# A change to a kernel

A Trainium2 kernel in Tile for eight cores. Each change is traced through the code before it is run; then its result is given, and at the end why.

## The inputs

From the reference program:

~~~python
kernel_name = 'mk_adj_resnorm_d2_adj_256_4a4ca0'
~~~

The reference program's inputs, by name, type and shape, before any split over the cores:

~~~text
x: bfloat16 [64, 256, 256]
adj: bfloat16 [64, 256, 256]
L0_gnn_W: bfloat16 [256, 256]
L0_gnn_b: bfloat16 [256]
L0_gnn_alpha: bfloat16 [1]
L1_gnn_w_se: bfloat16 [3, 256]
L1_gnn_b_se: bfloat16 [3]
L1_gnn_conv1_w: bfloat16 [256, 256, 1]
L1_gnn_bn1_g: bfloat16 [256]
L1_gnn_bn1_b: bfloat16 [256]
L1_gnn_bn1_m: bfloat16 [256]
L1_gnn_bn1_v: bfloat16 [256]
L1_gnn_conv2_w: bfloat16 [256, 256, 17]
L1_gnn_bn2_g: bfloat16 [256]
L1_gnn_bn2_b: bfloat16 [256]
L1_gnn_bn2_m: bfloat16 [256]
L1_gnn_bn2_v: bfloat16 [256]
L1_gnn_w_msg: bfloat16 [256, 256]
L1_gnn_b_msg: bfloat16 [256]
L1_gnn_w_ih: bfloat16 [768, 512]
L1_gnn_b_ih: bfloat16 [768]
L1_gnn_w_hh: bfloat16 [768, 256]
L1_gnn_b_hh: bfloat16 [768]
~~~

## The kernel

This version passes the check below.

~~~python
from concourse import mybir
import concourse.bass as bass
from concourse.masks import make_identity
BF = mybir.dt.bfloat16
F32 = mybir.dt.float32
ALU = mybir.AluOpType
ACT = mybir.ActivationFunctionType
AX = mybir.AxisListType
def input_shard_spec():
    ax = ("core_a", "core_b", "hbm")
    return {"x": (ax, None, None), "adj": (ax, None, None)}
def kernel(tc, ins, outs):
    nc = tc.nc
    V, S, G, T = nc.vector, nc.scalar, nc.gpsimd, nc.tensor
    out = outs[0]
    NB = 8
    from contextlib import ExitStack
    with ExitStack() as es:
        cp = es.enter_context(tc.tile_pool(name="const", bufs=1))
        bp = es.enter_context(tc.tile_pool(name="big", bufs=1))
        op = es.enter_context(tc.tile_pool(name="over", bufs=1))
        wp = es.enter_context(tc.tile_pool(name="wqp", bufs=1))
        sh = es.enter_context(tc.tile_pool(name="shared", bufs=1))
        wk = es.enter_context(tc.tile_pool(name="work", bufs=2))
        sp = es.enter_context(tc.tile_pool(name="small", bufs=3))
        ps = es.enter_context(tc.tile_pool(name="ps", bufs=4, space=bass.MemoryType.PSUM))
        pc = es.enter_context(tc.tile_pool(name="pc", bufs=2, space=bass.MemoryType.PSUM))
        pst = es.enter_context(tc.tile_pool(name="pst", bufs=2, space=bass.MemoryType.PSUM))
        def pbank(shape):
            return ps.tile(shape, F32, name="pb", tag="pb")
        def cbank(shape):
            return pc.tile(shape, F32, name="pc", tag="pc")
        def pbt(shape):
            return pst.tile(shape, BF, name="pt", tag="pt")
        x_sb = op.tile([128, 16, 256], BF, name="x_sb", offset=0)
        adj_sb = op.tile([128, 16, 256], BF, name="adj_sb", offset=8192)
        def load_pair(g):
            for eng, dst, src in ((nc.sync, adj_sb, ins["adj"]), (nc.scalar, x_sb, ins["x"])):
                eng.dma_start(
                    out=dst[:, 4 * g : 4 * g + 4, :].rearrange("p (b t) m -> p b (t m)", t=2),
                    in_=src[2 * g : 2 * g + 2].rearrange("b (p t) m -> p b (t m)", t=2),
                )
        load_pair(0)
        W_raw = sh.tile([128, 2, 256], BF, name="W_raw", offset=0)
        w1_raw = sh.tile([128, 2, 256], BF, name="w1_raw", offset=1024)
        wm_raw = sh.tile([128, 2, 256], BF, name="wm_raw", offset=2048)
        whh_raw = sh.tile([128, 6, 256], BF, name="whh_raw", offset=3072)
        wih_raw = sh.tile([128, 6, 512], BF, name="wih_raw", offset=6144)
        w2_raw = sh.tile([128, 2, 256, 17], BF, name="w2_raw", offset=12288)
        al_b = cp.tile([128, 1], BF, name="al_b")
        nc.sync.dma_start(out=al_b[:], in_=ins["L0_gnn_alpha"][:].partition_broadcast(128))
        nc.sync.dma_start(out=W_raw[:], in_=ins["L0_gnn_W"].rearrange("(c p) f -> p c f", p=128))
        b_bc = cp.tile([128, 256], BF, name="b_bc")
        nc.scalar.dma_start(out=b_bc[:], in_=ins["L0_gnn_b"][:].partition_broadcast(128))
        load_pair(1)
        load_pair(2)
        nc.sync.dma_start(out=wm_raw[:], in_=ins["L1_gnn_w_msg"].rearrange("(c p) f -> p c f", p=128))
        nc.sync.dma_start(out=w1_raw[:], in_=ins["L1_gnn_conv1_w"].rearrange("(c p) f o -> p c (f o)", p=128))
        ident = cp.tile([128, 128], BF, name="ident")
        make_identity(nc, ident[:])
        ones_r = cp.tile([1, 128], BF, name="ones_r")
        V.memset(ones_r[:], 1.0)
        ones_c = cp.tile([128, 1], BF, name="ones_c")
        V.memset(ones_c[:], 1.0)
        mhalf = cp.tile([128, 4], F32, name="mhalf")
        V.memset(mhalf[:], -0.5)
        vrow = cp.tile([32, 128], BF, name="vrow")
        V.memset(vrow[:], 0.0)
        w2v = ins["L1_gnn_conv2_w"].rearrange("(c p) f k -> p c f k", p=128)
        nc.sync.dma_start(
            out=adj_sb[:, 12:16, :].rearrange("p (b t) m -> p b (t m)", t=2),
            in_=ins["adj"][6:8].rearrange("b (p t) m -> p b (t m)", t=2),
        )
        nc.sync.dma_start(
            out=x_sb[:, 12:16, :].rearrange("p (b t) m -> p b (t m)", t=2),
            in_=ins["x"][6:8].rearrange("b (p t) m -> p b (t m)", t=2),
        )
        vo = {}
        r0 = 0
        for nm, c in (
            ("bn1_g", 2),
            ("bn2_g", 2),
            ("bn1_b", 2),
            ("bn2_b", 2),
            ("bn1_m", 2),
            ("bn2_m", 2),
            ("bn1_v", 2),
            ("bn2_v", 2),
            ("b_ih", 6),
            ("b_hh", 6),
        ):
            nc.sync.dma_start(out=vrow[r0 : r0 + c, :], in_=ins["L1_gnn_" + nm].rearrange("(c p) -> c p", p=128))
            vo[nm] = r0
            r0 += c
        wse_raw = cp.tile([3, 256], BF, name="wse_raw")
        nc.sync.dma_start(out=wse_raw[:], in_=ins["L1_gnn_w_se"][:, :])
        bm_row = cp.tile([1, 259], BF, name="bm_row")
        nc.sync.dma_start(out=bm_row[:, 0:256], in_=ins["L1_gnn_b_msg"][:].unsqueeze(0))
        nc.sync.dma_start(out=bm_row[:, 256:259], in_=ins["L1_gnn_b_se"][:].unsqueeze(0))
        for ic in range(2):
            nc.sync.dma_start(
                out=w2_raw[:, :, ic * 128 : ic * 128 + 128, :], in_=w2v[:, :, ic * 128 : ic * 128 + 128, :]
            )
        nc.sync.dma_start(out=whh_raw[:], in_=ins["L1_gnn_w_hh"].rearrange("(c p) f -> p c f", p=128))
        nc.sync.dma_start(out=wih_raw[:], in_=ins["L1_gnn_w_ih"].rearrange("(c p) f -> p c f", p=128))
        al = cp.tile([128, 1], F32, name="al")
        V.tensor_scalar(al[:], al_b[:], 1e-10, None, ALU.max)
        adjT = bp.tile([128, NB, 2, 256], BF, name="adjT")
        x1T = bp.tile([128, 2, NB, 256], BF, name="x1T")
        hP = bp.tile([128, 2, 2, NB, 2, 68], BF, name="hP")
        msg = bp.tile([128, 16, 256], BF, name="msg")
        nmpT = op.tile([128, NB, 2, 256], BF, name="nmpT", offset=0)
        cvT = op.tile([128, NB, 2, 256], BF, name="cvT", offset=8192)
        hPz = hP[:].rearrange("p i e b t c -> p (i e b t) c")
        G.memset(hPz[:, :, 0:2], 0.0)
        G.memset(hPz[:, :, 66:68], 0.0)
        FL = [cp.tile([128, 2, 4, 32], BF, name="FL%d" % g) for g in range(2)]
        FR = [cp.tile([128, 2, 4, 32], BF, name="FR%d" % g) for g in range(2)]
        for g in range(2):
            G.memset(FL[g][:], 0.0)
            G.memset(FR[g][:], 0.0)
            G.memset(FL[g][:, :, :, 14:16], 1.0)
            G.memset(FR[g][:, :, :, 12:14], 1.0)
        def wtrans(raw, oc_n, ic_n, nm, eng):
            t = cp.tile([128, ic_n, oc_n * 128], BF, name=nm)
            step = 2 if oc_n == 2 else 1
            for i0 in range(0, ic_n, step):
                p = pbt([128, step, oc_n * 128])
                for i in range(step):
                    ic = i0 + i
                    for oc in range(oc_n):
                        T.transpose(p[:, i, oc * 128 : oc * 128 + 128], raw[:, oc, ic * 128 : ic * 128 + 128], ident[:])
                if eng is S:
                    S.copy(out=t[:, i0 : i0 + step, :], in_=p[:])
                else:
                    V.tensor_copy(out=t[:, i0 : i0 + step, :], in_=p[:])
            return t
        deg = cp.tile([128, 16], F32, name="deg")
        dinv = cp.tile([128, 16], F32, name="dinv")
        sqd = cp.tile([128, 16], F32, name="sqd")
        asq = cp.tile([128, 16], F32, name="asq")
        def col(t, j):
            return t[:, j : j + 1]
        st = {}
        def l0_t(g):
            pt = pbt([128, 2, 2, 256])
            for b in range(2):
                for mc in range(2):
                    for c in range(2):
                        src = adj_sb[:, 4 * g + 2 * b + c, :].rearrange("p (m t) -> p t m", t=2)[:, mc]
                        T.transpose(pt[:, b, mc, c * 128 : c * 128 + 128], src, ident[:])
            st[g] = dict(pt=pt)
        def l0_deg(g):
            sl = slice(4 * g, 4 * g + 4)
            d0 = sp.tile([128, 4], F32, name="d0")
            if g == 0:
                V.tensor_reduce(out=d0[:], in_=adj_sb[:, 0:4, :], axis=AX.X, op=ALU.add)
            else:
                for j in range(4):
                    junk = wk.tile([128, 256], BF, name="junk")
                    S.activation(junk[:], adj_sb[:, 4 * g + j, :], ACT.Copy, accum_out=d0[:, j : j + 1])
            st["d0", g] = d0
        def l0_inv(g):
            sl = slice(4 * g, 4 * g + 4)
            d0 = st["d0", g]
            V.scalar_tensor_tensor(deg[:, sl], d0[:], 0.0, d0[:], ALU.is_equal, ALU.add)
            G.tensor_tensor(dinv[:, sl], deg[:, sl], mhalf[:], ALU.pow)
        def l0_sq(g):
            sl = slice(4 * g, 4 * g + 4)
            V.tensor_tensor(sqd[:, sl], deg[:, sl], dinv[:, sl], ALU.mult)
            V.tensor_scalar(asq[:, sl], sqd[:, sl], al[:], None, ALU.mult)
        def l0_a(g):
            sl = slice(4 * g, 4 * g + 4)
            pt = st[g]["pt"]
            aD = wk.tile([128, 4, 128], BF, name="aD", bufs=3)
            dS = wk.tile([128, 4, 128], BF, name="dS", bufs=3)
            for j in (2, 3, 0, 1):
                jj = 4 * g + j
                b, c = divmod(j, 2)
                if b:
                    V.tensor_scalar(adjT[:, 2 * g + b, c, :], pt[:, b, c, :], col(dinv, jj), None, ALU.mult)
                else:
                    S.activation(adjT[:, 2 * g + b, c, :], pt[:, b, c, :], ACT.Copy, scale=col(dinv, jj))
            for j in range(4):
                jj = 4 * g + j
                b, c = divmod(j, 2)
                V.scalar_tensor_tensor(
                    aD[:, j, :],
                    ident[:],
                    col(asq, jj),
                    adjT[:, 2 * g + b, c, c * 128 : c * 128 + 128],
                    ALU.mult,
                    ALU.add,
                )
                G.tensor_scalar(dS[:, j, :], ident[:], col(sqd, jj), None, ALU.mult)
            st[g].update(aD=aD, dS=dS)
        def l0_xb(g):
            sl = slice(4 * g, 4 * g + 4)
            xb = wk.tile([128, 4, 256], BF, name="xb")
            V.tensor_tensor(xb[:], x_sb[:, sl, :], b_bc[:].unsqueeze(1).broadcast_to((128, 4, 256)), ALU.add)
            st[g]["xb"] = xb
        def l0_b(g):
            s = st[g]
            hTs = []
            for b in range(2):
                p = pbank([128, 2, 256])
                for fc in range(2):
                    for nb in range(2):
                        for mc in range(2):
                            rhs = (
                                s["aD"][:, 2 * b + mc, :]
                                if mc == nb
                                else adjT[:, 2 * g + b, mc, nb * 128 : nb * 128 + 128]
                            )
                            T.matmul(
                                p[:, fc, nb * 128 : nb * 128 + 128],
                                lhsT=x_sb[:, 4 * g + 2 * b + mc, fc * 128 : fc * 128 + 128],
                                rhs=rhs,
                                start=mc == 0,
                                stop=mc == 1,
                            )
                hT = wk.tile([128, 2, 256], BF, name="hT%d" % b)
                S.copy(out=hT[:], in_=p[:])
                hTs.append(hT)
            s["hTs"] = hTs
        def l0_c(g):
            s = st[g]
            hTs = s["hTs"]
            mv = sp.tile([128, 4, 2], F32, name="mv")
            pys = []
            for b in range(2):
                p = pbank([128, 2, 256])
                for c in range(2):
                    for fc in range(2):
                        T.matmul(
                            p[:, c, :],
                            lhsT=hTs[b][:, fc, c * 128 : c * 128 + 128],
                            rhs=WT[:, fc, :],
                            start=fc == 0,
                            stop=False,
                        )
                    T.matmul(
                        p[:, c, :],
                        lhsT=s["dS"][:, 2 * b + c, :],
                        rhs=s["xb"][:, 2 * b + c, :],
                        start=False,
                        stop=True,
                    )
                for c in range(2):
                    bs = sp.tile([128, 6], F32, name="bs")
                    V.bn_stats(out=bs[:], in_=p[:, c, :])
                    V.bn_aggr(out=mv[:, 2 * b + c, :], in_=bs[:])
                pys.append(p)
            s["mv"], s["pys"] = mv, pys
        def l0_ln(g):
            s = st[g]
            mv, pys = s["mv"], s["pys"]
            rstd = sp.tile([128, 4], F32, name="rstd")
            V.scalar_tensor_tensor(rstd[:], deg[:, 4 * g : 4 * g + 4], 1e-5, mv[:, :, 1], ALU.mult, ALU.add)
            G.tensor_tensor(rstd[:], rstd[:], mhalf[:], ALU.pow)
            nmr = sp.tile([128, 4], F32, name="nmr")
            V.scalar_tensor_tensor(nmr[:], mv[:, :, 0], -1.0, rstd[:], ALU.mult, ALU.mult)
            x1 = wk.tile([128, 4, 256], BF, name="x1")
            for j in range(4):
                S.activation(
                    x1[:, j, :], pys[j // 2][:, j % 2, :], ACT.Identity, bias=nmr[:, j : j + 1], scale=rstd[:, j : j + 1]
                )
            s["x1"] = x1
        def l0_d(g):
            x1 = st[g]["x1"]
            pt = pbt([128, 2, 2, 256])
            for dc in range(2):
                for j in range(4):
                    T.transpose(
                        pt[:, dc, j // 2, (j % 2) * 128 : (j % 2) * 128 + 128], x1[:, j, dc * 128 : dc * 128 + 128], ident[:]
                    )
            V.tensor_copy(out=x1T[:, :, 2 * g : 2 * g + 2, :], in_=pt[:])
        def msgs(g):
            for j in range(4):
                b, c = 2 * g + j // 2, j % 2
                p = pbank([128, 256])
                for dc in range(2):
                    T.matmul(
                        p[:],
                        lhsT=x1T[:, dc, b, c * 128 : c * 128 + 128],
                        rhs=wmT[:, dc, 0:256],
                        start=dc == 0,
                        stop=False,
                    )
                T.matmul(p[:], lhsT=ones_r[:], rhs=bm_row[:, 0:256], start=False, stop=True)
                V.tensor_scalar(msg[:, 2 * b + c, :], p[:], 0.0, col(sqd, 2 * b + c), ALU.max, ALU.mult)
        def conv1(g):
            for oc in range(2):
                p = pbank([128, 4, 64, 2])
                for ic in range(2):
                    T.matmul(
                        p[:],
                        lhsT=w1T[:, ic, oc * 128 : oc * 128 + 128],
                        rhs=x1T[:, ic, 2 * g : 2 * g + 2, :],
                        start=ic == 0,
                        stop=ic == 1,
                    )
                S.activation(
                    hP[:, oc, :, 2 * g : 2 * g + 2, :, 2:66].rearrange("p e b t c -> p (b t) c e"),
                    p[:],
                    ACT.Relu,
                    bias=t1[:, oc : oc + 1],
                    scale=s1[:, oc : oc + 1],
                )
        def adj_s(q4):
            b0 = 4 * q4
            p = pbank([128, 2, 4, 3])
            for q in range(4):
                for c in range(2):
                    for dc in range(2):
                        T.matmul(
                            p[:, c, q, :],
                            lhsT=x1T[:, dc, b0 + q, c * 128 : c * 128 + 128],
                            rhs=wmT[:, dc, 256:259],
                            start=dc == 0,
                            stop=False,
                        )
                    T.matmul(p[:, c, q, :], lhsT=ones_r[:], rhs=bm_row[:, 256:259], start=False, stop=True)
            st["s", q4] = p
        def adj_feat(q4):
            p = st["s", q4]
            L, R = FL[q4], FR[q4]
            s = sp.tile([128, 2, 4, 3], F32, name="s")
            sq = sp.tile([128, 2, 4, 3], F32, name="sq")
            nsq = sp.tile([128, 2, 4, 1], F32, name="nsq")
            V.tensor_copy(out=s[:], in_=p[:])
            V.tensor_copy(out=R[:, :, :, 0:3], in_=s[:])
            V.tensor_tensor(R[:, :, :, 3:6], s[:], R[:, :, :, 0:3], ALU.subtract)
            V.tensor_copy(out=R[:, :, :, 6:12], in_=R[:, :, :, 0:6])
            for i in range(2):
                V.tensor_scalar(L[:, :, :, 3 * i : 3 * i + 3], R[:, :, :, 0:3], 2.0, None, ALU.mult)
                V.tensor_scalar(L[:, :, :, 6 + 3 * i : 9 + 3 * i], R[:, :, :, 3:6], 2.0, None, ALU.mult)
            V.tensor_tensor(sq[:], s[:], s[:], ALU.mult)
            V.tensor_reduce(out=nsq[:], in_=sq[:], axis=AX.X, op=ALU.add, negate=True)
            V.tensor_copy(out=L[:, :, :, 12:13], in_=nsq[:])
            V.tensor_tensor(L[:, :, :, 13:14], nsq[:], L[:, :, :, 12:13], ALU.subtract)
            V.tensor_copy(out=R[:, :, :, 14:16], in_=L[:, :, :, 12:14])
        def adj_tr(q4):
            L, R = FL[q4], FR[q4]
            pt = pbt([128, 2, 2, 128])
            for i, F in enumerate((L, R)):
                for c in range(2):
                    T.transpose(pt[:, i, c, :], F[:, c, :, :].rearrange("p b f -> p (b f)"), ident[:])
            FT = wk.tile([128, 2, 2, 128], BF, name="FT")
            V.tensor_copy(out=FT[:], in_=pt[:])
            st["FT", q4] = FT
        def adj_g(q4, qs):
            FT = st["FT", q4]
            pg = {q: pbank([128, 2, 256]) for q in qs}
            for mc in range(2):
                for q in qs:
                    rs = slice(32 * q, 32 * q + 32)
                    T.matmul(
                        pg[q][:, mc, :],
                        lhsT=FT[rs, 0, mc, :],
                        rhs=FT[rs, 1, :, :],
                        start=True,
                        stop=True,
                        tile_position=(32 * q, 0),
                    )
            for q in qs:
                A = wk.tile([128, 2, 256], BF, name="A")
                S.activation(A[:], pg[q][:], ACT.Exp)
                V.tensor_tensor(A[:], A[:], adjT[:, 4 * q4 + q, :, :], ALU.mult)
                st["A", 4 * q4 + q] = A
        def adj_n(q4, qs):
            for q in qs:
                bb = 4 * q4 + q
                A = st["A", bb]
                p = pbank([128, 2, 256])
                for dc in range(2):
                    for mc in range(2):
                        T.matmul(
                            p[:, dc, :],
                            lhsT=msg[:, 2 * bb + mc, dc * 128 : dc * 128 + 128],
                            rhs=A[:, mc, :],
                            start=mc == 0,
                            stop=mc == 1,
                        )
                S.copy(out=nmpT[:, bb, :, :], in_=p[:])
        wq = wp.tile([128, 2, 37, 256], BF, name="wq", offset=0)
        T0, T2, T1, T3, S02, S13, S01, S23, SA = 0, 5, 9, 13, 17, 21, 25, 29, 33
        pos = {}
        for ph, base in ((0, T0), (2, T2), (1, T1), (3, T3)):
            for i, k in enumerate(range(ph, 17, 4)):
                pos[k] = base + i
        def conv2_weights(ph):
            for n, k in enumerate(range(ph, 17, 4)):
                p = cbank([128, 2, 256])
                for ic in range(2):
                    for oc in range(2):
                        T.matmul(
                            p[:, ic, oc * 128 : oc * 128 + 128],
                            lhsT=w2_raw[:, oc, ic * 128 : ic * 128 + 128, k],
                            rhs=dg2[:, oc, :],
                            start=True,
                            stop=True,
                        )
                if n % 3 == 1:
                    V.tensor_copy(out=wq[:, :, pos[k], :], in_=p[:])
                else:
                    S.copy(out=wq[:, :, pos[k], :], in_=p[:])
        def wsum(d, a, b):
            V.tensor_tensor(wq[:, :, d : d + 4, :], wq[:, :, a : a + 4, :], wq[:, :, b : b + 4, :], ALU.add)
        def taps(base, n5):
            return [base, base + 1, base + 2, base + 3] + ([T0 + 4] if n5 else [])
        def conv2(q4):
            b0 = 4 * q4
            def P(i, sh_=0, n=68):
                return hP[:, :, i // 2, b0 : b0 + 4, i % 2, sh_ : sh_ + n]
            def lt(nm, n):
                return wk.tile([128, 2, 4, 68], BF, name=nm, tag=nm, bufs=1)
            def sub(nm, a, b, n):
                t = lt(nm, n)
                V.tensor_tensor(t[:, :, :, 0:n], a, b, ALU.subtract)
                return t
            L22 = hP[:, :, 1, b0 : b0 + 4, 1, :]
            E1 = sub("E1", P(2), P(3), 68)
            F1 = sub("F1", P(0, 1, 67), P(3, 0, 67), 67)
            L21 = sub("L21", P(1), P(3), 68)
            L23 = sub("L23", P(1, 1, 67), P(3, 0, 67), 67)
            E0 = sub("E0", P(0), P(1), 68)
            F0 = sub("F0", P(2), P(1), 68)
            L11 = sub("L11", E0[:], E1[:], 68)
            L13 = sub("L13", E0[:, :, :, 1:68], E1[:, :, :, 0:67], 67)
            L31 = sub("L31", F0[:, :, :, 0:67], F1[:, :, :, 0:67], 67)
            L33 = sub("L33", F0[:, :, :, 1:68], F1[:, :, :, 0:67], 67)
            def leaf(p, src, tp, oc, stop=True):
                n = 2 * len(tp)
                i = 0
                for ic in range(2):
                    for t, w in enumerate(tp):
                        T.matmul(
                            p,
                            lhsT=wq[:, ic, w, oc * 128 : oc * 128 + 128],
                            rhs=src[:, ic, :, t : t + 64],
                            start=i == 0,
                            stop=stop and i == n - 1,
                        )
                        i += 1
            for oc in range(2):
                pa = cbank([128, 4, 64])
                leaf(pa[:], L22, taps(SA, True), oc)
                m22 = wk.tile([128, 256], BF, name="m22")
                S.copy(out=m22[:], in_=pa[:].rearrange("p b c -> p (b c)"))
                pe = cbank([128, 2, 4, 64])
                leaf(pe[:, 0], E1, taps(S02, True), oc)
                leaf(pe[:, 1], F1, taps(S13, False), oc)
                ex = wk.tile([128, 2, 256], BF, name="ex")
                S.copy(out=ex[:], in_=pe[:].rearrange("p k b c -> p k (b c)"))
                pf = cbank([128, 2, 4, 64])
                leaf(pf[:, 0], L21, taps(S01, True), oc)
                leaf(pf[:, 1], L23, taps(S23, False), oc)
                e2 = wk.tile([128, 2, 256], BF, name="e2")
                S.copy(out=e2[:], in_=pf[:].rearrange("p k b c -> p k (b c)"))
                pq = wk.tile([128, 2, 256], BF, name="pq")
                V.tensor_tensor(pq[:], ex[:], m22[:].unsqueeze(1).broadcast_to((128, 2, 256)), ALU.add)
                rr = wk.tile([128, 2, 2, 256], BF, name="rr")
                for e in range(2):
                    V.tensor_tensor(
                        rr[:, e], pq[:], e2[:, e : e + 1, :].broadcast_to((128, 2, 256)), ALU.add
                    )
                    V.tensor_tensor(
                        rr[:, e].rearrange("p k (b c) -> p k b c", b=4),
                        rr[:, e].rearrange("p k (b c) -> p k b c", b=4),
                        x1T[:, oc, b0 : b0 + 4, :].rearrange("p b (k c e) -> p e k b c", e=2, k=2)[:, e],
                        ALU.add,
                    )
                for e in range(2):
                    po = cbank([128, 2, 4, 64])
                    for k in range(2):
                        src, base, n5 = (((L11, T0, True), (L31, T1, False)), ((L13, T2, False), (L33, T3, False)))[e][k]
                        tp = taps(base, False) + ([T0 + 4] if n5 else [])
                        leaf(po[:, k], src, tp, oc, stop=False)
                        T.matmul(
                            po[:, k].rearrange("p b c -> p (b c)"), lhsT=ident[:], rhs=rr[:, e, k, :], start=False, stop=True
                        )
                    S.activation(
                        cvT[:, b0 : b0 + 4, oc, :].rearrange("p b (k c e) -> p e k b c", e=2, k=2)[:, e],
                        po[:],
                        ACT.Relu,
                        bias=t2[:, oc : oc + 1],
                    )
        def gru(b0, nb):
            bs = slice(b0, b0 + nb)
            src_i = [cvT[:, bs, 0, :], cvT[:, bs, 1, :], nmpT[:, bs, 0, :], nmpT[:, bs, 1, :]]
            src_h = [x1T[:, 0, bs, :], x1T[:, 1, bs, :]]
            def gt(nm):
                return wk.tile([128, nb, 256], BF, name="%s%d" % (nm, b0), tag=nm, padded_shape=[128, 2, 256])
            yT = wk.tile([128, 2, nb, 256], BF, name="yT%d" % b0, tag="yT", padded_shape=[128, 2, 2, 256])
            for dc in range(2):
                def gate(gi, use_i, use_h, bank, stop=True):
                    p = bank([128, nb, 256])
                    o = gi * 256 + dc * 128
                    ops = []
                    if use_h:
                        ops += [(whhT[:, i, o : o + 128], src_h[i]) for i in range(2)]
                    if use_i:
                        ops += [(wihT[:, i, o : o + 128], src_i[i]) for i in (2, 3, 0, 1)]
                    for j, (l, r) in enumerate(ops):
                        T.matmul(p[:], lhsT=l, rhs=r, start=j == 0, stop=stop and j == len(ops) - 1)
                    return p
                pr = gate(0, True, True, pbank)
                r = gt("r")
                S.activation(r[:], pr[:], ACT.Sigmoid, bias=brz[:, dc : dc + 1])
                ph = gate(2, False, True, pbank)
                t = gt("t")
                V.scalar_tensor_tensor(t[:], ph[:], bhn[:, dc : dc + 1], r[:], ALU.add, ALU.mult)
                pn = gate(2, True, False, cbank, stop=False)
                pz = gate(1, True, True, cbank)
                z = gt("z")
                S.activation(z[:], pz[:], ACT.Sigmoid, bias=brz[:, 2 + dc : 3 + dc])
                T.matmul(pn[:], lhsT=ident[:], rhs=t[:], start=False, stop=True)
                n = gt("n")
                S.activation(n[:], pn[:], ACT.Tanh, bias=bin_[:, dc : dc + 1])
                xx = x1T[:, dc, bs, :]
                d = gt("d")
                V.tensor_tensor(d[:], xx, n[:], ALU.subtract)
                V.tensor_tensor(d[:], z[:], d[:], ALU.mult)
                f = gt("f")
                V.tensor_tensor(f[:], xx, n[:], ALU.add)
                V.tensor_tensor(yT[:, dc, :, :], f[:], d[:], ALU.add)
            return yT
        ov = out.rearrange("(r b) (p t) f -> b p r (t f)", r=8, t=2)
        def finish(cc, recv, every, b0, nb, yT):
            nj = 2 * nb
            ob = wk.tile([128, nj, 256], BF, name="ob%d" % b0, tag="ob", padded_shape=[128, 4, 256])
            pt = pst.tile([128, nj, 256], BF, name="pt", tag="pt", padded_shape=[128, 4, 256])
            mv = sp.tile([128, 4, 2], F32, name="mv2")
            for j in range(nj):
                for dc in range(2):
                    T.transpose(
                        pt[:, j, dc * 128 : dc * 128 + 128],
                        yT[:, dc, j // 2, (j % 2) * 128 : (j % 2) * 128 + 128],
                        ident[:],
                    )
                bs = sp.tile([128, 6], F32, name="bs2")
                V.bn_stats(out=bs[:], in_=pt[:, j, :])
                V.bn_aggr(out=mv[:, j, :], in_=bs[:])
            rstd = sp.tile([128, 4], F32, name="rstd2")
            V.tensor_scalar(rstd[:, 0:nj], mv[:, 0:nj, 1], 1e-5, None, ALU.add)
            G.tensor_tensor(rstd[:, 0:nj], rstd[:, 0:nj], mhalf[:, 0:nj], ALU.pow)
            for j in range(nj):
                V.tensor_scalar(
                    ob[:, j, :], pt[:, j, :], mv[:, j, 0:1], rstd[:, j : j + 1], ALU.subtract, ALU.mult
                )
            ev = every[:].rearrange("p r c f -> p r (c f)")
            inc = cc.remote_dma_broadcast_einops(
                ev, ob[:].rearrange("p c f -> p (c f)"), remote_sem=recv, repeat="R p f -> S p R f"
            )
            cc.wait_inc(recv, inc, acquire=[ev])
            for b in range(nb):
                nc.sync.dma_start(
                    out=ov[b0 + b], in_=every[:, :, 2 * b : 2 * b + 2, :].rearrange("p r t f -> p r (t f)")
                )
        with tc.manual_schedule(
            engines={
                mybir.EngineType.PE,
                mybir.EngineType.Activation,
                mybir.EngineType.DVE,
                mybir.EngineType.Pool,
            }
        ):
            l0_deg(0)
            l0_t(0)
            l0_inv(0)
            l0_sq(0)
            l0_a(0)
            WT = wtrans(W_raw, 2, 2, "WT", V)
            l0_xb(0)
            l0_b(0)
            l0_t(1)
            l0_deg(1)
            l0_inv(1)
            l0_sq(1)
            l0_a(1)
            l0_c(0)
            l0_b(1)
            l0_deg(2)
            l0_inv(2)
            l0_t(2)
            l0_xb(1)
            l0_ln(0)
            l0_sq(2)
            l0_c(1)
        wmT = cp.tile([128, 2, 259], BF, name="wmT")
        p = pbt([128, 2, 260])
        for ic in range(2):
            for oc in range(2):
                T.transpose(p[:, ic, oc * 128 : oc * 128 + 128], wm_raw[:, oc, ic * 128 : ic * 128 + 128], ident[:])
            T.transpose(p[:, ic, 256:259], wse_raw[:, ic * 128 : ic * 128 + 128], ident[:3, :3])
        S.copy(out=wmT[:], in_=p[:, :, 0:259])
        w1T = wtrans(w1_raw, 2, 2, "w1T", S)
        l0_d(0)
        l0_a(2)
        l0_xb(2)
        l0_ln(1)
        l0_deg(3)
        pt = pbt([128, 32])
        T.transpose(pt[:], vrow[:], ident[:32, :32])
        cv = cp.tile([128, 32], F32, name="cv")
        V.tensor_copy(out=cv[:], in_=pt[:])
        s12 = cp.tile([128, 4], F32, name="s12")
        t12 = cp.tile([128, 4], F32, name="t12")
        V.tensor_scalar(s12[:], cv[:, vo["bn1_v"] : vo["bn1_v"] + 4], 1e-5, None, ALU.add)
        G.tensor_tensor(s12[:], s12[:], mhalf[:], ALU.pow)
        V.tensor_tensor(s12[:], s12[:], cv[:, vo["bn1_g"] : vo["bn1_g"] + 4], ALU.mult)
        V.tensor_tensor(t12[:], s12[:], cv[:, vo["bn1_m"] : vo["bn1_m"] + 4], ALU.mult)
        V.tensor_tensor(t12[:], cv[:, vo["bn1_b"] : vo["bn1_b"] + 4], t12[:], ALU.subtract)
        s1, s2, t1, t2 = s12[:, 0:2], s12[:, 2:4], t12[:, 0:2], t12[:, 2:4]
        brz = cp.tile([128, 4], F32, name="brz")
        V.tensor_tensor(brz[:], cv[:, vo["b_ih"] : vo["b_ih"] + 4], cv[:, vo["b_hh"] : vo["b_hh"] + 4], ALU.add)
        bin_ = cv[:, vo["b_ih"] + 4 : vo["b_ih"] + 6]
        bhn = cv[:, vo["b_hh"] + 4 : vo["b_hh"] + 6]
        dg2 = cp.tile([128, 2, 128], BF, name="dg2")
        for c in range(2):
            V.tensor_scalar(dg2[:, c, :], ident[:], s2[:, c : c + 1], None, ALU.mult)
        l0_b(2)
        l0_inv(3)
        msgs(0)
        l0_t(3)
        l0_sq(3)
        conv1(0)
        l0_c(2)
        l0_d(1)
        l0_a(3)
        l0_xb(3)
        l0_ln(2)
        conv2_weights(2)
        l0_b(3)
        msgs(1)
        conv1(1)
        l0_c(3)
        adj_s(0)
        conv2_weights(3)
        l0_d(2)
        adj_feat(0)
        l0_ln(3)
        wsum(S23, T2, T3)
        msgs(2)
        adj_tr(0)
        conv1(2)
        conv2_weights(0)
        wsum(S02, T0, T2)
        l0_d(3)
        adj_g(0, (0, 1))
        conv2_weights(1)
        adj_s(1)
        wsum(S01, T0, T1)
        adj_feat(1)
        adj_n(0, (0, 1))
        msgs(3)
        adj_g(0, (2, 3))
        conv1(3)
        wsum(SA, S01, S23)
        wsum(S13, T1, T3)
        adj_n(0, (2, 3))
        adj_tr(1)
        for qs in ((0, 1), (2, 3)):
            adj_g(1, qs)
            adj_n(1, qs)
        whhT = wtrans(whh_raw, 6, 2, "whhT", S)
        wihT = wtrans(wih_raw, 6, 4, "wihT", S)
        ev = [sh.tile([128, 8, 4, 256], BF, name="every%d" % i, offset=16384 * i) for i in range(2)]
        evs = [e[:].rearrange("p r c f -> p r (c f)") for e in ev]
        with tc.collective(replica_groups=[list(range(8))], shared_outs=evs, sems=2) as cc:
            conv2(0)
            finish(cc, cc.sems[0], ev[0], 0, 2, gru(0, 2))
            finish(cc, cc.sems[1], ev[1], 2, 2, gru(2, 2))
        conv2(1)
        ev = [wp.tile([128, 8, 2, 256], BF, name="every%d" % (4 + i), offset=8192 * i) for i in range(4)]
        evs = [e[:].rearrange("p r c f -> p r (c f)") for e in ev]
        with tc.collective(replica_groups=[list(range(8))], shared_outs=evs, sems=4) as cc:
            for i in range(4):
                finish(cc, cc.sems[i], ev[i], 4 + i, 1, gru(4 + i, 1))
~~~

## The check

Each version is built for the chip and then run in the instruction-level simulator with its race detector on. The run must end, and the outputs must be finite and agree with the reference within bounds. A version can fail by a data race, a semaphore race, a deadlock, NaN or inf, wrong values, a read of memory that it has not written, or a refusal by the build. The simulator fills memory that was never written with NaN and refuses most reads of bytes that still belong to an earlier tile. Tile gives a tile its slot at its first write; tiles of one tag take their slots in the order in which the code first writes them, while other ready work may be reordered; a deadlock over slots is found when the kernel is built.

## Change 1, to the kernel above

~~~diff
--- before.py
+++ after.py
@@ -1,5 +1,6 @@
 from concourse import mybir
 import concourse.bass as bass
+from concourse.libnrt import CoreAddress, get_dma_mask_from_physical, logical_to_physical_core_id
 from concourse.masks import make_identity
 BF = mybir.dt.bfloat16
 F32 = mybir.dt.float32
@@ -9,6 +10,9 @@
 def input_shard_spec():
     ax = ("core_a", "core_b", "hbm")
     return {"x": (ax, None, None), "adj": (ax, None, None)}
+def chip_cores(arm):
+    first = arm.logical - arm.logical % 8
+    return [logical_to_physical_core_id(first + r, arm.node_id_4, trn_type="TRN2") for r in range(8)]
 def kernel(tc, ins, outs):
     nc = tc.nc
     V, S, G, T = nc.vector, nc.scalar, nc.gpsimd, nc.tensor
@@ -32,6 +36,7 @@
             return pc.tile(shape, F32, name="pc", tag="pc")
         def pbt(shape):
             return pst.tile(shape, BF, name="pt", tag="pt")
+        pid = nc.sync.partition_id()
         x_sb = op.tile([128, 16, 256], BF, name="x_sb", offset=0)
         adj_sb = op.tile([128, 16, 256], BF, name="adj_sb", offset=8192)
         def load_pair(g):
@@ -527,7 +532,7 @@
                 V.tensor_tensor(yT[:, dc, :, :], f[:], d[:], ALU.add)
             return yT
         ov = out.rearrange("(r b) (p t) f -> b p r (t f)", r=8, t=2)
-        def finish(cc, recv, every, b0, nb, yT):
+        def finish(cc, recv, every, b0, nb, yT, p2p=False):
             nj = 2 * nb
             ob = wk.tile([128, nj, 256], BF, name="ob%d" % b0, tag="ob", padded_shape=[128, 4, 256])
             pt = pst.tile([128, nj, 256], BF, name="pt", tag="pt", padded_shape=[128, 4, 256])
@@ -550,14 +555,36 @@
                     ob[:, j, :], pt[:, j, :], mv[:, j, 0:1], rstd[:, j : j + 1], ALU.subtract, ALU.mult
                 )
             ev = every[:].rearrange("p r c f -> p r (c f)")
-            inc = cc.remote_dma_broadcast_einops(
-                ev, ob[:].rearrange("p c f -> p (c f)"), remote_sem=recv, repeat="R p f -> S p R f"
-            )
-            cc.wait_inc(recv, inc, acquire=[ev])
-            for b in range(nb):
-                nc.sync.dma_start(
-                    out=ov[b0 + b], in_=every[:, :, 2 * b : 2 * b + 2, :].rearrange("p r t f -> p r (t f)")
-                )
+            obf = ob[:].rearrange("p c f -> p (c f)")
+            if not p2p:
+                inc = cc.remote_dma_broadcast_einops(ev, obf, remote_sem=recv, repeat="R p f -> S p R f")
+                cc.wait_inc(recv, inc, acquire=[ev])
+            else:
+                for arm in tc.SwitchCoreId([mybir.EngineType.Pool]):
+                    phys = chip_cores(arm)
+                    masks = [get_dma_mask_from_physical(c, phys[0]) for c in phys]
+                    me = arm.logical % 8
+                    to = CoreAddress.from_physical(phys[0])
+                    cc.remote_dma(
+                        ev[:, me, :],
+                        obf,
+                        remote_sem=recv,
+                        pid=to.pnc,
+                        routing_id=to.rid,
+                        dma_engine_mask=masks[me],
+                    )
+                    if me == 0:
+                        cc.wait_inc(recv, sum(bin(m).count("1") for m in masks), acquire=[ev])
+            def store():
+                for b in range(nb):
+                    nc.sync.dma_start(
+                        out=ov[b0 + b], in_=every[:, :, 2 * b : 2 * b + 2, :].rearrange("p r t f -> p r (t f)")
+                    )
+            if p2p:
+                with tc.If(pid == 0):
+                    store()
+            else:
+                store()
         with tc.manual_schedule(
             engines={
                 mybir.EngineType.PE,
@@ -676,5 +703,8 @@
         ev = [wp.tile([128, 8, 2, 256], BF, name="every%d" % (4 + i), offset=8192 * i) for i in range(4)]
         evs = [e[:].rearrange("p r c f -> p r (c f)") for e in ev]
         with tc.collective(replica_groups=[list(range(8))], shared_outs=evs, sems=4) as cc:
+            ys = [gru(4, 1)]
             for i in range(4):
-                finish(cc, cc.sems[i], ev[i], 4 + i, 1, gru(4 + i, 1))
+                if i < 3:
+                    ys.append(gru(5 + i, 1))
+                finish(cc, cc.sems[i], ev[i], 4 + i, 1, ys[i], True)
~~~

### Trace

1. The diff, in order.
 - An import of `CoreAddress`, `get_dma_mask_from_physical` and `logical_to_physical_core_id`.
 - `chip_cores(arm)`: a list of 8 physical core ids.
 - `pid = nc.sync.partition_id()`: a value on the SP queue, taken before the loads.
 - `finish` gains `p2p=False`. Its broadcast and `wait_inc` move under `not p2p`. The other branch has a `tc.SwitchCoreId` on Pool, each arm with one `remote_dma` from `ob` to `ev[:, me, :]`, and a `wait_inc` under `me == 0`.
 - The stores move into `store()`, under `tc.If(pid == 0)` when `p2p` is set.
 - The last loop issues `gru(5 + i, 1)` ahead of `finish(i)`, passing `True`. It touches tags `yT`, `r`, `t`, `z`, `n`, `d`, `f`, `ob`, PSUM tags `pb`, `pc`, `pt`, and semaphores `cc.sems[0..3]`.

2. First collective. Its two calls `finish(cc, cc.sems[0], ev[0], 0, 2, gru(0, 2))` and its twin leave `p2p` False. `obf` is the same access pattern the broadcast had inline. The broadcast, the wait and two stores per call follow in the old order. This half is unchanged in effect.

3. Order of `yT`. Tag `yT` sits in `wk`, so it has 2 slots. `ys = [gru(4, 1)]` takes one slot and trip i=0 takes the other with `gru(5, 1)`. `finish` then transposes `ys[0]`. On trip i=1, `gru(6, 1)` needs the slot of `ys[0]`, whose last readers are those transposes, already written in the code. On trip i=2, `gru(7, 1)` needs the slot of `ys[1]`, whose readers came in `finish(1)`. Trip i=3 adds no gru, and `ys[3]` exists. The question of a third live `yT` closes: at each first write the slot's last readers are earlier in code order.

4. Other tags in that order. In one `gru`, each `dc` writes one each of `r`, `t`, `z`, `n`, `d`, `f`, all consumed within the same `dc`, so two slots suffice. PSUM per `dc`: `pr` and `ph` from four `pb` slots; `pn` and `pz` from two `pc` slots. `pn` stays open until `T.matmul(pn[:], lhsT=ident[:], rhs=t[:], start=False, stop=True)`, and `pz` needs only the other slot. On the next `dc`, `pn` takes a slot that the Sigmoid of `pz` or the Tanh frees. `pt` is used only by `finish`, one per call with two slots. No cycle appears. The open `pn` group and `pz` are separate bank-padded tiles, so `pz`'s first matmul, which clears written-bits over its own bank as the Trainium skill's PSUM page says, leaves `pn` alone.

5. Shapes of the send. `ob` is `[128, 2, 256]` with `nb` = 1, flattened to `[128, 512]`. `every` is `[128, 8, 2, 256]`, so `ev` is `[128, 8, 512]` and `ev[:, me, :]` is `[128, 512]`. Sizes match. Both are SBUF and bf16. Core me=0 writes row 0, me=3 row 3, me=7 row 7: eight disjoint rows on core 0, so no two senders touch the same bytes.

6. Destination memory. The `every4..7` tiles lie at offsets 0, 8192, 16384 and 24576 of `wp`, each 8192 bytes. They cover 32768 of the 37888 bytes per partition of `wq`. The last readers of `wq` are the matmuls of `conv2(1)`, on every core. Could a fast core write into core 0 while core 0 still reads `wq`? The sends are in `tc.collective(..., shared_outs=evs, sems=4)`, which still declares the same four tiles and whose ready signals peers wait for. The declaration names `ev` as memory that peers write, and it precedes every send, so nothing printed removes this gate.

7. The semaphore count. Each sender uses `masks[me]`, with `masks[c]` computed from source `phys[c]` to destination `phys[0]`. Core 0 waits for `sum(bin(m).count("1") for m in masks)`. The Trainium skill's DMA page says a completion is counted by participating engines, each posting a +1 ordered after its data, and that only the full count means all landed. If a send posts one increment per engine in its mask, the target is exactly the sum of eight sends. Can a partial set meet it? All eight contributions are needed, each `recv` serves one `finish`, and i selects a different semaphore. A later send cannot fill in for an earlier one. How `remote_dma` counts under a mask is not in the printed lines; the argument and the sum are built from the same masks.

8. The arms. `me = arm.logical % 8` and `first = arm.logical - arm.logical % 8`, so in the arms of the eight cores `first` is 0 and `phys[0]` is logical core 0. Core 0 also sends to itself with `masks[0]`, which the sum includes. Its arm issues the send before its wait, so the wait cannot block its own contribution. Cores 1 to 7 wait for nothing on `recv`, and nothing increments theirs. No cycle: senders need the cores' ready state, core 0's included, which precedes its waits.

9. Pool ordering. The `wait_inc` for trip 0 may stand on Pool ahead of `G.tensor_tensor(rstd[:, 0:nj], ...)` for trip 1. Does that hang? Core 0's wait on `sems[0]` needs only trip-0 sends from all cores, and no trip-0 send needs core 0's trip-1 work. It is slower, but not circular.

10. Reuse of `ob`. Tag `ob` has two slots. Trip 2 overwrites the slot sent in trip 0. On core 0 the receive wait covers its own send; on cores 1 to 7 there is no receive wait. The send is an accessor of `ob`, and the tile's release depends on all accessors, so the V write of trip 2 waits on the send. The sender-side completion is inside `remote_dma`; no printed line bypasses it.

11. The stores. `with tc.If(pid == 0)` reads an SP value, and the stores are on `nc.sync`, the same engine. Core 0's stores read `every[:, :, 0:2, :]`, acquired by `acquire=[ev]`. All eight rows are written by then. Cores 1 to 7 skip the stores, so they never read an `every` that nobody wrote on them.

12. Coverage of the output. `ov` has `r=8`, so one core's stores for `b0 + b` = 4..7 cover all eight shards. Core 0 thus writes all of rows b = 0..7. Cores 1 to 7 write only b = 0..3. If their copies of `out` are compared too, b = 4..7 would be unwritten there. Whether they are compared is not shown; the printed lines leave core 0's output complete.

13. Forecast. The slot order closes in steps 3 and 4, the destination rows in step 5, and the wait total in step 7. The riskiest new access is the SP read of `every` on core 0 after eight separate senders; `cc.wait_inc(recv, sum(...), acquire=[ev])` closes it. What remains is the skipped output on the other cores and the unprinted increment rule of a masked send. Neither is shown to fail, so a pass is the likelier result.

Verdict before the run: it passes the check (chance of passing: 66 in 100).

### Result

The version passed the check.

## Why change 1 passed

A near version read memory that it had not written, or went out of bounds:

~~~text
concourse.bass_interp.WorkerFailure: Worker process crashed during simulation: 2 (exit code 1), 3 (exit code 1), 5 (exit code 1), 6 (exit code 1), 7 (exit code 1), 8 (exit code 1)
Worker 2 raised RuntimeError: Attempt to read data for sbuf tensor every4_1809 (id: 215) accessed memory that's potentially conflicting with
- wq_205 (line 390, id: 38)
(The other workers' errors are in this exception's `raised`, and on stderr.)
~~~

From that version to this one:

~~~diff
--- before.py
+++ after.py
@@ -37,4 +37,5 @@
         def pbt(shape):
             return pst.tile(shape, BF, name="pt", tag="pt")
+        pid = nc.sync.partition_id()
         x_sb = op.tile([128, 16, 256], BF, name="x_sb", offset=0)
         adj_sb = op.tile([128, 16, 256], BF, name="adj_sb", offset=8192)
@@ -575,8 +576,14 @@
                     if me == 0:
                         cc.wait_inc(recv, sum(bin(m).count("1") for m in masks), acquire=[ev])
-            for b in range(nb):
-                nc.sync.dma_start(
-                    out=ov[b0 + b], in_=every[:, :, 2 * b : 2 * b + 2, :].rearrange("p r t f -> p r (t f)")
-                )
+            def store():
+                for b in range(nb):
+                    nc.sync.dma_start(
+                        out=ov[b0 + b], in_=every[:, :, 2 * b : 2 * b + 2, :].rearrange("p r t f -> p r (t f)")
+                    )
+            if p2p:
+                with tc.If(pid == 0):
+                    store()
+            else:
+                store()
         with tc.manual_schedule(
             engines={
~~~

The easiest place to break was the read of `every` by the stores. Only the core with `me == 0` receives the peer sends and declares their count with `cc.wait_inc(recv, ..., acquire=[ev])`. On the other seven cores no one writes the `every4..7` tiles, whose bytes at offsets 0 to 32767 of `wp` still belong to `wq`.

The near version issued `nc.sync.dma_start(out=ov[b0 + b], in_=every[...])` on every core. Its message names exactly that pair: a read of `every4_1809` against `wq_205`, raised on worker 2. The crash list has workers 2, 3, 5, 6, 7 and 8; only worker 2's error is printed, so a like cause on the others is likely.

Here `with tc.If(pid == 0): store()` keeps those cores from reading. On core 0 the acquire makes the stores wait for all eight senders' increments, a total built from the same masks that the sends use. The eight destination rows `ev[:, me, :]` are disjoint, and each `finish` has its own semaphore. The deciding rule, that most reads of bytes still belonging to an earlier tile are refused, this store's DMA read among them, comes from the check and the message.

On a chip. No chip run of this version is shown, and a pass in the simulator leaves that open.

The trace in hindsight. The forecast was right. Step 11 decided it: cores other than 0 skip the stores and so never read an unwritten `every`.

Step 9 is false in "`wait_inc` for trip 0 may stand on Pool ahead of" the `rstd` op and in "It is slower": by default `wait_inc` executes nothing and holds no engine; later accesses of `ev` wait. That nothing is circular is true. Step 8's "its wait cannot block its own contribution" and "precedes its waits" picture the same Pool wait, though its no-cycle finding stands. Its "Cores 1 to 7 wait for nothing on `recv`, and nothing increments theirs" is false: the join after the arms pads those cores up to core 0's total, and what accesses `ev` after the join waits for that total. Step 10's "On core 0 the receive wait covers its own send" is false as a guard of `ob`: the wait gates accesses of `ev`, not those of `ob`, so on core 0 too the reuse of the `ob` slot rests on the send's own completion.

The pass settles, for the simulator, the doubts of step 12 about b = 4..7 on the other cores and of step 7 about the masked count. Steps 6, 7, 10 and 12 rested partly on unprinted behaviour.

To carry over. When a broadcast to all cores becomes sends to one core, check that every later read of the receive buffer is confined to that core, especially where the buffer overlays an earlier tile.
